# A change to a kernel

A Trainium2 kernel in raw Bass. Each change is traced through the code before it is run; then its result is given, and at the end why.

## The inputs

From the reference program:

~~~python
kernel_name = 'mk_audio_tower_d1_tok_audfeat256_r4_8f0d27'
~~~

The reference program's inputs, by name, type and shape:

~~~text
x: float32 [64, 1, 10240]
L0_tok_conv0_w: float32 [128, 1, 10]
L0_tok_conv0_b: float32 [128]
L0_tok_conv1_w: float32 [128, 128, 8]
L0_tok_conv1_b: float32 [128]
L0_tok_conv2_w: float32 [128, 128, 4]
L0_tok_conv2_b: float32 [128]
L0_tok_conv3_w: float32 [128, 128, 4]
L0_tok_conv3_b: float32 [128]
L0_tok_n0_w: float32 [128]
L0_tok_n0_b: float32 [128]
L0_tok_n1_w: float32 [128]
L0_tok_n1_b: float32 [128]
L0_tok_n2_w: float32 [128]
L0_tok_n2_b: float32 [128]
L0_tok_n3_w: float32 [128]
L0_tok_n3_b: float32 [128]
L0_tok_n4_w: float32 [128]
L0_tok_n4_b: float32 [128]
L0_tok_mlp_w1: float32 [128, 512]
L0_tok_mlp_b1: float32 [512]
L0_tok_mlp_w2: float32 [512, 512]
L0_tok_mlp_b2: float32 [512]
L0_tok_mlp_w3: float32 [512, 1]
L0_tok_mlp_b3: float32 [1]
L0_attn_Q: float32 [8, 32, 64]
L0_attn_K: float32 [8, 32, 64]
L0_attn_VO: float32 [8, 64, 64]
L0_ffn_hl_w: float32 [4, 16, 64]
L0_ffn_hl_b: float32 [4, 16]
L0_ffn_wq: float32 [4, 4, 16, 16]
L0_ffn_wk: float32 [4, 16, 16]
L0_ffn_wv: float32 [4, 16, 16]
L0_ffn_gate_w: float32 [4, 4, 64]
L0_ffn_gate_b: float32 [4, 4]
L0_ffn_ln_g: float32 [16]
L0_ffn_ln_b: float32 [16]
L0_ffn_fc1_w: float32 [16, 16]
L0_ffn_fc1_b: float32 [16]
L0_ffn_fc2_w: float32 [16, 16]
L0_ffn_fc2_b: float32 [16]
L0_ffn_fnorm_g: float32 [16]
L0_ffn_fnorm_b: float32 [16]
L0_ffn_fgate_w: float32 [4, 64]
~~~

## The kernel

This version passes the check below. Parts that the changes do not touch are left out, as marked.

~~~python
from contextlib import ExitStack
import numpy as np
import concourse.bass as bass
from concourse import mybir
F32 = mybir.dt.float32
BF16 = mybir.dt.bfloat16
F32R = mybir.dt.float32r
ALU = mybir.AluOpType
ACT = mybir.ActivationFunctionType
AX = mybir.AxisListType
P = 128
B = 64
C = 128
BANK = 512
# ... lines 15 to 23 left out
NGRP = B // G
WIN = K0 + 1
WROWS = 16
JW = P // WROWS
# ... lines 28 to 30 left out
GX = G * CH0
def ge(eng, sem, value):
    if not isinstance(value, int) or value > 0:
        eng.wait_ge(sem, value)
def mark(eng, sem):
    eng.sem_inc(sem, 1)
# ... lines 37 to 59 left out
class Weights:
    def __init__(self, area, sem):
        self.place = {}
        for entries, at in ((MLP_KEPT, 0), (MLP_RAW, size(MLP_KEPT)), (LATER, size(MLP_KEPT))):
            for name, parts, shape in entries:
                n = int(np.prod(shape))
                v = area[0:parts, at:at + n]
                self.place[name] = v.rearrange("p (a b) -> p a b", b=shape[1]) if len(shape) == 2 else v
                at += n
# ... lines 69 to 83 left out
def conv_phase(nc, sem, d, wts, feat, spare):
    with ExitStack() as ph:
        def tmp(name, shape, dt=F32):
            return ph.enter_context(nc.sbuf_tensor("cv_" + name, shape, dt))
# ... lines 88 to 94 left out
        NX = GX // P
        sdx = tmp("sdx", [P, NX * JW])
        rcx = tmp("rcx", [P, NX * JW])
        rows = tmp("rows", [P, NX * JW, WROWS])
# ... lines 99 to 119 left out
        cols = tmp("cols", [P, 9])
# ... lines 121 to 125 left out
        NT = BANK // P
# ... lines 127 to 134 left out
        pv = ph.enter_context(nc.psum_tensor("pv", [P, NT], F32))
        pr = ph.enter_context(nc.psum_tensor("pr", [P, BANK], F32))
# ... lines 137 to 155 left out
        s_poolmark, s_pemark, s_spmark = sem("s_poolmark"), sem("s_pemark"), sem("s_spmark")
# ... lines 157 to 181 left out
        def prev(i, t):
            at = [x[0] for x in slots(i)].index(t)
            if at > 0:
                return (i,) + slots(i)[at - 1]
# ... lines 186 to 195 left out
        def first_after(i, t, at):
            return t == min(x[0] for x in slots(i) if x[0] >= at)
# ... lines 198 to 222 left out
        def _(sp):
            sp.dma_start(xw[0][:, :], d["x"][:, 0, :]).then_inc(s_x, 16)
            for t, n in ((w0, "w0"), (wmask, "wmask"), (ident, "ident"), (cols, "cols"), (n0bw, "n0bw"),
# ... lines 226 to 233 left out
            with sp.Fori(0, NGRP // 2 - 1) as pair:
                for u in range(2):
                    sp.wait_ge(s_split, pair * 2 + (u + 1))
                    mark(sp, s_spmark)
# ... lines 238 to 240 left out
        def _(pool):
            def edges0(m, buf):
                pool.wait_ge(s_a0free, (m + 1) * NQ)
                mark(pool, s_poolmark)
# ... lines 245 to 247 left out
                for to, at in ((0, 4), (1, 3)):
                    pool.tensor_copy(h[:, :, to, 0:1], h[:, :, at, 0:1]).then_inc(s_halo0, 1)
                for to, at in ((e, e - 2), (e + 1, e - 3)):
                    pool.tensor_copy(h[:, :, to, M - 1:M], h[:, :, at, M - 1:M]).then_inc(s_halo0, 1)
            def edges(i, t, kind, part):
                pool.wait_ge(s_lo, n12_of(i, t))
                mark(pool, s_poolmark)
# ... lines 255 to 262 left out
            def spread(g):
# ... lines 264 to 266 left out
                mark(pool, s_poolmark)
                pool.tensor_copy(rows[:, :, 0:WROWS - 1], rcx[:, :].unsqueeze(2).broadcast_to((P, NX * JW, WROWS - 1))).then_inc(s_rows, 1)
            def split(g, u):
# ... lines 270 to 272 left out
                mark(pool, s_poolmark)
                pool.tensor_copy(xs[u][:, HI, :], xw[u][:, :]).then_inc(s_xhi, 1)
                pool.wait_ge(s_xhi, g + 1)
                mark(pool, s_poolmark)
# ... lines 277 to 288 left out
            pool.memset(rows[:, :, WROWS - 1:WROWS], 1.0)
# ... lines 290 to 297 left out
        def _(pe):
# ... lines 299 to 302 left out
            pe.matmul(pa[:, 2, 0:3], onesm[:, :], cols[:, 0:3], start=True, stop=True).then_inc(s_pprep, 1)
            def stat_z(g, u, sets):
                pe.wait_ge(s_x, (g + 1) * 16)
                if sets is not None:
# ... lines 307 to 310 left out
            def stat_v(g, sets):
                pe.wait_ge(s_zused, g + 1)
                if sets is not None:
# ... lines 314 to 317 left out
            def stat_t(g, sets):
                pe.wait_ge(s_rows, g + 1)
                if sets is not None:
                    pe.wait_ge(s_a0free, sets)
                mark(pe, s_pemark)
                for x in range(NX):
                    m = pe.transpose(pa[:, x // NT, (x % NT) * P:(x % NT + 1) * P],
                                     rows[:, x * JW:(x + 1) * JW, :].rearrange("p j r -> p (j r)"), ident[:, :])
                m.then_inc(s_tr, 1)
            def conv0(m, gp, s):
                x = xs[gp][:, :, s * CH0:(s + 1) * CH0]
# ... lines 329 to 338 left out
            def var(n, b):
# ... lines 340 to 342 left out
                for x in range(NT):
                    m = pe.matmul(pv[:, x:x + 1], sq[b][:, x * P:(x + 1) * P], vcol[:, :], start=True, stop=True)
# ... lines 345 to 350 left out
            def tile(i, u, t, kind, part, var_at=None, spread_at=None):
# ... lines 352 to 364 left out
                for at in range(total):
                    if at == var_at and prev(i, t):
                        var(n - 1, 1 - b)
                    if at == spread_at and prev(i, t):
                        spread(n - 1)
                    (a, c), k = PASSES[at // taps[kind]], at % taps[kind]
                    m = pe.matmul(pc[:, b, :], ws[:, a, first_tap[kind] + k, :], src[k][:, c], start=(at == 0), stop=(at == total - 1))
# ... lines 372 to 419 left out
        def _(act):
# ... lines 421 to 434 left out
            def deviation(n):
# ... lines 436 to 438 left out
                act.activation(sd[:, :], pv[:, :], ACT.Sqrt, bias=epsc[:, 0:1]).then_inc(s_sd, 1)
            def relu(i, t, kind, part, n, b):
# ... lines 441 to 443 left out
                act.activation(part_of(kind, part, HI), shaped(kind, yn[b][:, :]), ACT.Relu,
                               bias=cols[:, COL[kind][1]:COL[kind][1] + 1]).then_inc(s_relu, 1)
# ... lines 446 to 473 left out
        def _(dve):
# ... lines 475 to 492 left out
            dve.tensor_tensor(bc[:, :], cols[:, 0:3], pa[:, 2, 0:3], ALU.subtract)
# ... lines 494 to 524 left out
            def normalise(i, t, kind, part, n, b):
# ... lines 526 to 530 left out
                dve.scalar_tensor_tensor(yn[b][:, :], y[b][:, :], cols[:, g:g + 1], pr[:, :], ALU.mult,
                                         ALU.mult).then_inc(s_yn, 1)
            def finish(i, t, kind, part, n, b):
                dve.wait_ge(s_yn, n)
                bias = cols[:, COL[kind][1]:COL[kind][1] + 1]
# ... lines 536 to 598 left out
def mlp_phase(nc, sem, d, wts, feat, imp):
# ... lines 600 to 603 left out
    NT = B * T // BANK
    BT = BANK // T
    with ExitStack() as ph:
        def tmp(name, shape, dt=F32):
            return ph.enter_context(nc.sbuf_tensor("ml_" + name, shape, dt))
        w1, w2, w3, b12, b3 = (wts["mlp_" + n] for n in ("w1", "w2", "w3", "b12", "b3"))
# ... lines 610 to 619 left out
        p3 = ph.enter_context(nc.psum_tensor("ml_p3", [P, B], F32))
# ... lines 621 to 664 left out
        def _(act):
# ... lines 666 to 681 left out
            act.activation(imp[:, :], p3[:, :], ACT.Sigmoid, bias=b3[:, 0:1]).then_inc(s_sig, 1)
# ... lines 683 to 718 left out
def pool_phase(nc, sem, wts, feat, imp, tok):
    NB = BANK // TN
    NT = B // NB
    with ExitStack() as ph:
        def tmp(name, shape, dt=F32):
            return ph.enter_context(nc.sbuf_tensor("po_" + name, shape, dt))
        ident, upto, before, centre, iota, gb = (wts[n] for n in ("ident", "upto", "before", "centre", "iota", "n4"))
        one = tmp("one", [P, P])
        epsc = tmp("epsc", [P, 1])
        rsum = tmp("rsum", [P, B])
        cs = tmp("cs", [P, 2, B])
        share = [tmp(f"share{i}", [P, NB, TN]) for i in range(2)]
        wm = [tmp(f"wm{i}", [P, NB, TN]) for i in range(2)]
        XB = BANK // P
# ... lines 733 to 740 left out
        py = ph.enter_context(nc.psum_tensor("po_py", [P, 2, BANK], F32))
        pv = ph.enter_context(nc.psum_tensor("po_pv", [P, XB], F32))
        pr = ph.enter_context(nc.psum_tensor("po_pr", [P, BANK], F32))
# ... lines 744 to 769 left out
        def _(pe):
            wts.wait(pe)
            pe.wait_ge(s_imp, 1)
            pe.matmul(pr[:, 0:B], one[:, :], imp[:, :], start=True, stop=True).then_inc(s_sum, 1)
            pe.wait_ge(s_imp, 3)
            pe.matmul(pp[:, 0:B], upto[:, :], imp[:, :], start=True, stop=True)
            pe.matmul(pp[:, B:2 * B], before[:, :], imp[:, :], start=True, stop=True).then_inc(s_sum, 1)
            def body(it, r, has):
# ... lines 778 to 782 left out
                if has(3):
                    ge(pe, s_sq, j - 2)
                    ge(pe, s_dev, j - 3)
                    for x in range(XB):
                        m = pe.matmul(pv[:, x:x + 1], sq[1 - r][:, x * P:(x + 1) * P], vcol[:, :], start=True, stop=True)
# ... lines 788 to 808 left out
        def _(act):
            wts.wait(act)
            def body(it, r, has):
# ... lines 812 to 817 left out
                if has(3):
                    act.wait_ge(s_var, j - 2)
                    ge(act, s_diag, j - 3)
                    act.activation(sd[:, :], pv[:, :], ACT.Sqrt, bias=epsc[:, 0:1]).then_inc(s_dev, 1)
                if has(4):
# ... lines 823 to 825 left out
                    act.activation(dst, yn[r][:, :].rearrange("p (b n) -> p b n", n=TN), ACT.Relu, bias=gb[:, 1:2],
                                   scale=gb[:, 0:1]).then_inc(s_relu, 1)
# ... lines 828 to 834 left out
        def _(dve):
# ... lines 836 to 840 left out
            dve.reciprocal(rsum[:, :], pr[:, 0:B]).then_inc(s_imp, 1)
# ... lines 842 to 845 left out
            dve.tensor_copy(cs[:, :, :], pp[:, 0:2 * B].rearrange("p (a b) -> p a b", a=2)).then_inc(s_rec, 1)
# ... lines 847 to 874 left out
def layernorm(dve, act, s_v, s_a, count, x, out, work, stat, groups, width, eps):
# ... lines 876 to 890 left out
    def scalar():
# ... lines 892 to 894 left out
        act.activation(stat[:, 1, 0:groups], stat[:, 1, 0:groups], ACT.Sqrt, bias=eps, scale=1.0 / width).then_inc(s_a, 1)
    return vector, scalar
D = TN
H1, R1 = 8, 32
NH, NE, DH = 4, 4, 16
def norm_phase(nc, sem, name, tok, xn):
    with ExitStack() as ph:
        work = ph.enter_context(nc.sbuf_tensor(name + "_work", [P, B, D], F32))
        stat = ph.enter_context(nc.sbuf_tensor(name + "_stat", [P, 2, B], F32))
# ... lines 904 to 906 left out
        v, a = layernorm(nc.vector, nc.scalar, s_v, s_a, 0, tok[:, :, :], xn[:, :, 0:D], work[:, :, :], stat, B, D, epsc[:, 0:1])
# ... lines 908 to 916 left out
def attn_phase(nc, sem, wts, xn, tok):
    GB = BANK // P
    NG = B // GB
    HB = P // R1
    HG = H1 // HB
    QP = 1 + 2 * HG
    SCALE = 1.0 / float(np.sqrt(D))
    with ExitStack() as ph:
        def tmp(name, shape, dt=F32):
            return ph.enter_context(nc.sbuf_tensor("at_" + name, shape, dt))
        def bank(name, shape):
            return ph.enter_context(nc.psum_tensor("at_" + name, shape, F32))
# ... lines 929 to 932 left out
        kT = [tmp(f"kT{i}", [P, HG, HB, BANK]) for i in range(2)]
        mx = tmp("mx", [P, 2, H1])
        ex = [tmp(f"ex{i}", [P, HG, HB, P]) for i in range(2)]
        exT = [tmp(f"exT{i}", [P, HG, HB, P]) for i in range(2)]
# ... lines 937 to 939 left out
        pS = bank("pS", [P, HG, BANK])
        pT = bank("pT", [P, HG, BANK])
        pO = bank("pO", [P, HG, BANK])
        pM = bank("pM", [P, BANK])
        pR = bank("pR", [P, D])
        s_zero, s_xs, s_q, s_qev = (sem("at_" + n) for n in ("zero", "xs", "q", "qev"))
        s_pemark, s_poolmark = sem("at_pemark"), sem("at_poolmark")
        s_s, s_max, s_sub, s_exp, s_t, s_ev = (sem("at_" + n) for n in ("s", "max", "sub", "exp", "t", "ev"))
        s_pv, s_rs, s_ctx, s_ct, s_cev, s_pr, s_add = (sem("at_" + n) for n in ("pv", "rs", "ctx", "ct", "cev", "pr", "add"))
        PIECES = {(0, 1): 0, (1, 0): 1, (1, 1): 2, (2, 1): 3, (3, 0): 4}
        block = ph.enter_context(nc.Block())
        def before(it, r, slot):
            g = it * 2 + r // GB
            if isinstance(g, int) and g >= NG - 1:
                return QP * NG
            return (g + 1) * QP + sum(1 for at in PIECES if at < (r % GB, slot))
        def piece_at(it, r, slot):
            g = it * 2 + r // GB
            if isinstance(g, int) and g >= NG - 1:
                return None
            return PIECES.get((r % GB, slot))
        @block.gpsimd
        def _(pool):
            pool.tensor_copy(xs[:, :, :], xn[:, 0:GB, 0:D]).then_inc(s_xs, 1)
            with pool.Fori(1, NG) as g:
                pool.wait_ge(s_q, g * QP - (QP - 1))
                mark(pool, s_poolmark)
                pool.tensor_copy(xs[:, :, :], xn[:, bass.ds(g * GB, GB), 0:D]).then_inc(s_xs, 1)
        @block.tensor
        def _(pe):
            wts.wait(pe)
            def piece(g, k):
                if k == 0:
                    pe.wait_ge(s_xs, g + 1)
                    ge(pe, s_qev, g * QP)
                    mark(pe, s_pemark)
                    for b in range(GB):
                        m = pe.transpose(pM[0:D, b * P:(b + 1) * P], xs[:, b, :], ident[:, :])
                else:
                    pe.wait_ge(s_qev, g * QP + k)
                    m = pe.matmul(pM[:, :], wqk[:, k - 1, :], xT[:, :], start=True, stop=True)
                m.then_inc(s_q, 1)
            for k in range(QP):
                piece(0, k)
            def body(it, r, has):
                j, g, b4, gp = it * 8 + r, it * 2 + r // GB, r % GB, r // GB
                cols = slice(b4 * P, b4 * P + P)
                for hg in range(HG):
                    if has(0):
                        if b4 == 0 and hg == 0:
                            pe.wait_ge(s_qev, (g + 1) * QP)
                        ge(pe, s_sub, j * HG + (hg - 1))
                        pe.matmul(pS[:, hg, :], qT[gp][:, hg, cols], kT[gp][:, hg, :, cols],
                                  start=True, stop=True).then_inc(s_s, 1)
                    if has(1):
                        pe.wait_ge(s_exp, j * HG + (hg - 1))
# ... lines 996 to 999 left out
                    if hg == 0 and has(3):
                        pe.wait_ge(s_ctx, j - 2)
                        pe.wait_ge(s_qev, before(it, r, 0))
# ... lines 1003 to 1005 left out
                    if hg == 0 and has(2):
# ... lines 1007 to 1010 left out
                        for h in range(H1):
                            at = (h % HB) * (D + 1)
                            m = pe.matmul(pO[:, h // HB, at:at + D + 1], exT[r % 2][:, h // HB, h % HB, :], rhs,
                                          start=True, stop=True)
                        m.then_inc(s_pv, 1)
                    if has(0) and piece_at(it, r, hg) is not None:
                        ge(pe, s_cev, j - 2)
                        piece(g + 1, piece_at(it, r, hg))
# ... lines 1019 to 1024 left out
            steps(pe, B, 3, 8, body)
        @block.scalar
        def _(act):
            def take(g, k, gp):
                act.wait_ge(s_q, g * QP + (k + 1))
                if k == 0:
                    act.activation(xT[:, :], pM[0:D, :], ACT.Copy).then_inc(s_qev, 1)
                elif k <= HG:
                    act.activation(qT[gp][:, k - 1, :], pM[:, :], ACT.Copy).then_inc(s_qev, 1)
                else:
                    if isinstance(g, int) and g == 0:
                        act.wait_ge(s_zero, 1)
                    for i in range(HB):
                        rows = slice(R1 * i, R1 * i + R1)
                        m = act.activation(kT[gp][rows, k - 1 - HG, i, :], pM[rows, :], ACT.Copy)
                    m.then_inc(s_qev, 1)
            for k in range(QP):
                take(0, k, 0)
            act.wait_ge(s_zero, 2)
            def exp(j, hg, buf):
                act.wait_ge(s_sub, j * HG + (hg + 1))
                e = ex[buf][:, hg, :, :]
                act.activation(e, e, ACT.Exp, scale=SCALE).then_inc(s_exp, 1)
            def body(it, r, has):
                j, g, gp = it * 8 + r, it * 2 + r // GB, r // GB
                for hg in range(HG):
                    if has(1):
# ... lines 1052 to 1054 left out
                        ge(act, s_pv, j - 2)
                        act.activation(exT[1 - r % 2][:, hg, :, :], pT[:, hg, :].rearrange("p (i t) -> p i t", i=HB),
# ... lines 1057 to 1061 left out
                    if has(0) and hg == 1:
                        exp(j, 0, r % 2)
                    if has(0) and piece_at(it, r, hg) is not None:
                        take(g + 1, piece_at(it, r, hg), 1 - gp)
            steps(act, B, 3, 8, body)
        @block.vector
        def _(dve):
            for i in range(2):
                dve.memset(kT[i][:, :, :, :], 0.0).then_inc(s_zero, 1)
            def body(it, r, has):
                j = it * 8 + r
                for hg in range(HG):
                    if has(0):
                        dve.wait_ge(s_s, j * HG + (hg + 1))
                        sc = pS[:, hg, :].rearrange("p (i u) -> p i u", i=HB)
                        m = mx[:, r % 2, HB * hg:HB * (hg + 1)]
                        dve.tensor_reduce(m, sc, AX.X, ALU.max).then_inc(s_max, 1)
                        dve.wait_ge(s_max, j * HG + (hg + 1))
                        ge(dve, s_t, j * HG + (hg - 3))
                        dve.tensor_tensor(ex[r % 2][:, hg, :, :], sc, m.unsqueeze(2).broadcast_to((P, HB, P)),
                                          ALU.subtract).then_inc(s_sub, 1)
                    if hg == 0 and has(2):
                        dve.wait_ge(s_pv, j - 1)
                        o = pO[:, :, 0:HB * (D + 1)].rearrange("p h (i e) -> p h i e", i=HB)
                        q = rs[:, r % 2, :].rearrange("p (h i) -> p h i", h=HG)
                        dve.reciprocal(q, o[:, :, :, D:D + 1].rearrange("p h i e -> p h (i e)")).then_inc(s_rs, 1)
                        dve.wait_ge(s_rs, j - 1)
                        ge(dve, s_ct, j - 3)
                        dve.tensor_tensor(cx[r % 2][:, :, :].rearrange("p (h i) e -> p h i e", h=HG), o[:, :, :, 0:D],
                                          q.unsqueeze(3).broadcast_to((P, HG, HB, D)), ALU.mult).then_inc(s_ctx, 1)
                    if hg == 1 and has(3):
                        dve.wait_ge(s_pr, j - 2)
                        b = j - 3
                        t = tok[:, b, :] if isinstance(b, int) else tok[:, bass.ds(b, 1), :].rearrange("p a n -> p (a n)")
                        dve.tensor_tensor(t, t, pR[:, :], ALU.add).then_inc(s_add, 1)
            steps(dve, B, 3, 8, body)
def mix_phase(nc, sem, wts, xn, fx):
    GB = BANK // P
    NG = B // GB
    QP = 8
# ... lines 1102 to 1108 stand in the diff
        def tmp(name, shape, dt=F32):
            return ph.enter_context(nc.sbuf_tensor("mx_" + name, shape, dt))
        def bank(name, shape):
            return ph.enter_context(nc.psum_tensor("mx_" + name, shape, F32))
        ident, causal, hlw, hlbc, hlb = (wts[n] for n in ("ident", "causal", "hlw", "hlb_col", "hlb"))
        wqk, wv, selg, gateb = (wts[n] for n in ("ffq", "ffv", "selg", "gateb"))
        lng, lnb = wts["lng"], wts["lnb"]
        ident4 = tmp("ident4", [P, NE, P], BF16)
        causal4 = tmp("causal4", [P, NE, P], BF16)
        xs = tmp("xs", [P, GB, D])
        xT, sxT = tmp("xT", [D, BANK]), tmp("sxT", [P, BANK])
        qT = [tmp(f"qT{i}", [P, NE, BANK]) for i in range(2)]
        kT = [tmp(f"kT{i}", [P, BANK]) for i in range(2)]
        v1 = [tmp(f"v1_{i}", [P, GB, P]) for i in range(2)]
# ... lines 1123 to 1129 stand in the diff
        rs, gl = tmp("rs", [P, GB * NE, NH]), tmp("gl", [P, GB * NE, NH * NE])
        lg, wg = tmp("lg", [P, GB, NH * NE]), tmp("wg", [P, GB * NE, NH])
        top, tot = tmp("top", [P, GR]), tmp("tot", [P, GR])
        prod, half = tmp("prod", [P, GB, NE, D]), tmp("half", [P, GB, 2, D])
        fg, sqs = tmp("fg", [P, GB, D]), tmp("sqs", [P, GB, D])
        mean, istd = tmp("mean", [P, GR]), tmp("istd", [P, GR])
        resid, epsc = tmp("resid", [P, D]), tmp("epsc", [P, 1])
        pS = bank("pS", [P, NH, BANK])
        pT = bank("pT", [P, NE, P])
        pO = bank("pO", [P, BANK])
        pG = bank("pG", [P, BANK])
        pM = bank("pM", [P, BANK])
# ... lines 1142 to 1148 stand in the diff
        block = ph.enter_context(nc.Block())
        def piece_at(it, r, slot):
            g = it * 2 + r // GB
            if isinstance(g, int) and g >= NG - 1:
                return None
            return 2 * (r % GB) + slot
        def earlier(it, r, by):
            return it * 2 + (r - by) // GB, (r - by) // GB % 2, (r - by) % GB
        def group_at(it, r, has, lag):
            if not has(lag) or (r - lag) % GB:
                return None
            return it * 2 + (r - lag) // GB, (r - lag) // GB % 2
        def bound(v, top):
            return min(v, top) if isinstance(v, int) else v
        @block.gpsimd
        def _(pool):
            pool.tensor_copy(xs[:, :, :], xn[:, 0:GB, 0:D]).then_inc(s_xs, 1)
            def mixture(g, gp):
                pool.wait_ge(s_c, g * LINKS + 10)
                mark(pool, s_poolmark)
                pool.tensor_tensor(prod[:, :, :, :].rearrange("p b e (n d) -> p (b e) n d", d=DH),
                                   raw[gp][:, :, 0:D].rearrange("p k (n d) -> p k n d", d=DH),
                                   wg[:, :, :].unsqueeze(3).broadcast_to((P, GB * NE, NH, DH)), ALU.mult).then_inc(s_prod, 1)
                pool.wait_ge(s_prod, g + 1)
                mark(pool, s_poolmark)
                pool.tensor_tensor(half[:, :, :, :], prod[:, :, 0:2, :], prod[:, :, 2:4, :], ALU.add).then_inc(s_half, 1)
                pool.wait_ge(s_half, 2 * g + 1)
                mark(pool, s_poolmark)
                pool.tensor_tensor(half[:, :, 0, :], half[:, :, 0, :], half[:, :, 1, :], ALU.add).then_inc(s_half, 1)
                pool.wait_ge(s_half, 2 * g + 2)
                mark(pool, s_poolmark)
                pool.tensor_tensor(fg[:, :, :], half[:, :, 0, :], resid[:, :].unsqueeze(1).broadcast_to((P, GB, D)), ALU.add).then_inc(s_fg, 1)
            def body(it, r, has):
                g = it * 2 + r // GB
                if has(0) and r % GB == 0 and piece_at(it, r, 0) is not None:
                    pool.wait_ge(s_q, g * QP + 1)
                    mark(pool, s_poolmark)
# ... lines 1186 to 1192 stand in the diff
        @block.tensor
        def _(pe):
            wts.wait(pe)
            pe.wait_ge(s_prep, 2)
            def piece(g, k, gp):
                if k == KX:
                    pe.wait_ge(s_xs, g + 1)
                    ge(pe, s_qev, g * QP)
                    mark(pe, s_pemark)
                    for b in range(GB):
                        m = pe.transpose(pM[0:D, b * P:(b + 1) * P], xs[:, b, :], ident[:, :])
                else:
                    pe.wait_ge(s_qev, g * QP + k)
                    mark(pe, s_pemark)
                    if k == KSX:
                        m = pe.matmul(pM[:, :], hlw[:, :], xT[:, :], start=True, stop=True)
                    elif k == KV:
                        for b in range(GB):
                            m = pe.matmul(pM[:, b * P:(b + 1) * P], sxT[:, b * P:(b + 1) * P], wv[:, :], start=True, stop=True)
                    else:
                        m = pe.matmul(pM[:, :], wqk[:, NE if k == KK else k - KQ, :], sxT[:, :], start=True, stop=True)
                m.then_inc(s_q, 1)
            piece(0, KX, 0)
            pe.wait_ge(s_qev, 1)
            for n in range(NH):
                m = pe.matmul(pM[:, n * DH:(n + 1) * DH], xT[:, n * P:(n + 1) * P], hlw[:, n * HP:n * HP + DH], start=True, stop=True)
            m.then_inc(s_res, 1)
            pe.wait_ge(s_resid, 1)
            for k in range(1, QP):
                piece(0, k, 0)
            def scores(it, r):
                j, g, b4, gp = it * 8 + r, it * 2 + r // GB, r % GB, r // GB
                cols = slice(b4 * P, b4 * P + P)
                for n in range(NH):
                    if n % 2 == 0:
                        ge(pe, s_exp, 2 * j - 3 + n // 2)
                    pe.matmul(pS[:, n, :], ident4[:, 0, :], causal4[:, :, :].rearrange("p e t -> p (e t)"), start=True, stop=False)
                if b4 == 0:
                    pe.wait_ge(s_qev, g * QP + KV)
                for e in range(NE):
                    for n in range(NH):
                        rows = slice(n * HP, (n + 1) * HP)
                        m = pe.matmul(pS[:, n, e * P:(e + 1) * P], qT[gp][rows, e, cols], kT[gp][rows, cols],
                                      start=False, stop=(e == NE - 1))
                m.then_inc(s_s, 1)
            def scores_T(it, r):
# ... lines 1239 to 1265 stand in the diff
                if has(1):
                    scores_T(it, r)
                if has(0):
                    pe.wait_ge(s_max, 2 * j + 2)
# ... lines 1270 to 1278 stand in the diff
                if has(0) and piece_at(it, r, 1) is not None:
                    piece(g + 1, piece_at(it, r, 1), 1 - gp)
            steps(pe, B, LAG, 8, body)
        @block.scalar
        def _(act):
            wts.wait(act)
            def take(g, k, gp):
                act.wait_ge(s_q, g * QP + (k + 1))
                if k == KX:
                    act.activation(xT[:, :], pM[0:D, :], ACT.Copy).then_inc(s_qev, 1)
                elif k == KSX:
                    ge(act, s_msk, g)
                    act.activation(sxT[:, :], pM[:, :], ACT.Identity, bias=hlbc[:, 0:1]).then_inc(s_qev, 1)
                else:
                    dst = kT[gp][:, :] if k == KK else v1[gp][:, :, :].rearrange("p b n -> p (b n)") if k == KV else qT[gp][:, k - KQ, :]
                    act.activation(dst, pM[:, :], ACT.Copy).then_inc(s_qev, 1)
            for k in range(QP):
# ... lines 1296 to 1306 stand in the diff
                if has(0) and piece_at(it, r, 0) is not None:
                    take(g + 1, piece_at(it, r, 0), 1 - gp)
                if has(1):
# ... lines 1310 to 1326 stand in the diff
            steps(act, B, LAG, 8, body)
        @block.vector
        def _(dve):
            wts.wait(dve)
            blocks = (P, NE, P)
            dve.tensor_copy(ident4[:, :, :], ident[:, :].unsqueeze(1).broadcast_to(blocks)).then_inc(s_prep, 1)
            dve.tensor_copy(causal4[:, :, :], causal[:, :].unsqueeze(1).broadcast_to(blocks)).then_inc(s_prep, 1)
            dve.memset(mx[:, :, :], 0.0).then_inc(s_prep, 1)
            dve.memset(epsc[:, :], 1e-8)
            dve.wait_ge(s_prep, 3)
            dve.wait_ge(s_res, 1)
            dve.tensor_tensor(resid[:, :], pM[:, 0:D], hlb[:, :], ALU.add).then_inc(s_resid, 1)
            def zeros(g, gp):
                dve.wait_ge(s_qev, g * QP + KSX + 1)
                ge(dve, s_om, (g - 1) * GB)
                dve.tensor_scalar(mskT[gp][:, :], sxT[:, :], 0.0, None, ALU.not_equal).then_inc(s_msk, 1)
            zeros(0, 0)
            lv = lg[:, :, :].rearrange("p b (n f) -> p (b n) f", n=NH)
            fv = fg[:, :, :].rearrange("p b (n d) -> p (b n) d", d=DH)
            sv = sqs[:, :, :].rearrange("p b (n d) -> p (b n) d", d=DH)
            def link(g, k, ins):
                ins.then_inc(s_c, 1)
                dve.wait_ge(s_c, g * LINKS + k)
            def over(a, width):
                return a[:, :].unsqueeze(2).broadcast_to((P, GR, width))
            def logits(g, gp):
                dve.wait_ge(s_raw, (g + 1) * GB)
                link(g, 1, dve.reciprocal(rs[:, :, :], raw[gp][:, :, D:D + NH]))
                link(g, 2, dve.tensor_tensor(gl[:, :, :].rearrange("p k (n f) -> p k n f", n=NH),
                                             raw[gp][:, :, D + NH:WG].rearrange("p k (n f) -> p k n f", n=NH),
                                             rs[:, :, :].unsqueeze(3).broadcast_to((P, GB * NE, NH, NE)), ALU.mult))
                link(g, 3, dve.tensor_reduce(lg[:, :, :], gl[:, :, :].rearrange("p (b e) k -> p b k e", e=NE), AX.X, ALU.add))
                link(g, 4, dve.tensor_tensor(lg[:, :, :], lg[:, :, :], gateb[:, :].unsqueeze(1).broadcast_to((P, GB, NH * NE)), ALU.add))
                link(g, 5, dve.tensor_reduce(top[:, :], lv, AX.X, ALU.max))
                link(g, 6, dve.tensor_tensor(lv, lv, over(top, NE), ALU.subtract))
            def gates(g, gp):
                dve.wait_ge(s_e, g + 1)
                link(g, 7, dve.tensor_reduce(tot[:, :], lv, AX.X, ALU.add))
                link(g, 8, dve.reciprocal(tot[:, :], tot[:, :]))
                link(g, 9, dve.tensor_tensor(lv, lv, over(tot, NE), ALU.mult))
                link(g, 10, dve.tensor_tensor(wg[:, :, :].rearrange("p (b e) n -> p b e n", e=NE),
                                              lg[:, :, :].rearrange("p b (n e) -> p b e n", n=NH),
                                              rs[:, :, :].rearrange("p (b e) n -> p b e n", e=NE), ALU.mult))
            def centred(g, gp):
                dve.wait_ge(s_fg, g + 1)
                link(g, 11, dve.tensor_reduce(mean[:, :], fv, AX.X, ALU.add))
                link(g, 12, dve.tensor_scalar(mean[:, :], mean[:, :], 1.0 / DH, None, ALU.mult))
                link(g, 13, dve.tensor_tensor(fv, fv, over(mean, DH), ALU.subtract))
            def spread_of(g, gp):
                dve.wait_ge(s_sqs, g + 1)
                link(g, 14, dve.tensor_reduce(istd[:, :], sv, AX.X, ALU.add))
            def scaled(g, gp):
                dve.wait_ge(s_std, g + 1)
                link(g, 15, dve.reciprocal(istd[:, :], istd[:, :]))
                link(g, 16, dve.tensor_tensor(fv, fv, over(istd, DH), ALU.mult))
                link(g, 17, dve.tensor_tensor(fv, fv, lng.unsqueeze(1).broadcast_to((P, GR, DH)), ALU.mult))
                b = g * GB
                dst = fx[:, b:b + GB, 0:D] if isinstance(b, int) else fx[:, bass.ds(b, GB), 0:D]
                link(g, 18, dve.tensor_tensor(dst.rearrange("p b (n d) -> p b n d", d=DH), fg[:, :, :].rearrange("p b (n d) -> p b n d", d=DH),
                                              lnb.unsqueeze(1).unsqueeze(1).broadcast_to((P, GB, NH, DH)), ALU.add))
            def body(it, r, has):
                j, gp = it * 8 + r, r // GB
                cols = slice(r % GB * P, r % GB * P + P)
                def on(lag, work):
                    at = group_at(it, r, has, lag)
                    if at:
                        work(*at)
                if has(0):
                    dve.wait_ge(s_s, j + 1)
                    for p in range(2):
# ... lines 1397 to 1415 stand in the diff
def gain_bias(x, g, b):
    shape = (P, B * NH, DH)
    v = x.rearrange("p b (n d) -> p (b n) d", d=DH)
    return (lambda dve: dve.tensor_tensor(v, v, g[:, :].unsqueeze(1).broadcast_to(shape), ALU.mult),
            lambda dve: dve.tensor_tensor(v, v, b[:, :].unsqueeze(1).broadcast_to(shape), ALU.add))
def token_phase(nc, sem, name, wts, src, out, two, dram=None):
    GB = BANK // P
    NT = B // GB
    WO = D if two else NH
    with ExitStack() as ph:
        def tmp(n, shape):
            return ph.enter_context(nc.sbuf_tensor(name + n, shape, F32))
        def bank(n, shape):
            return ph.enter_context(nc.psum_tensor(name + n, shape, F32))
        ident, wa, ba, wb = wts["ident"], wts["fc1"], wts["fc1b"], wts["fc2" if two else "fgate"]
        bb = wts["fc2b"]
        GR = GB * NH
        mean = tmp("mean", [P, GR])
        hid = tmp("hid", [P, GB, D])
        lg = [tmp(f"lg{i}", [P, GB, NH]) for i in range(2)]
        top, tot = tmp("top", [P, GB]), tmp("tot", [P, GB])
        xs, fT, msk, hr, hT = ([tmp(f"{n}{i}", [P if n == "xs" else D, GB * D if n == "xs" else BANK]) for i in range(2)]
                               for n in ("xs", "fT", "msk", "hr", "hT"))
        pX, pH, pY = bank("pX", [D, 2, BANK]), bank("pH", [D, 2, BANK]), bank("pY", [P, 2, BANK])
        s_xs, s_t, s_fT, s_msk, s_h, s_hr, s_hT, s_y, s_out = (
            sem(name + n) for n in ("xs", "t", "fTs", "msks", "h", "hrs", "hTs", "y", "out"))
        block = ph.enter_context(nc.Block())
        s_pemark, s_poolmark = sem(name + "pemark"), sem(name + "poolmark")
        rhs_in, s_in = (hT, s_hT) if two else (fT, s_fT)
        s_c = sem(name + "c")
        s_top, s_e, s_tok, s_dma = sem(name + "top"), sem(name + "e"), sem(name + "tok"), sem(name + "dma")
        DEEP = 2
        LAG = 2 if two else 1
        if not two:
            @block.sync
            def _(sp):
                rows = dram.rearrange("b c n -> c b n")
                for j in range(NT):
                    sp.wait_ge(s_tok, j + 1)
                    sp.dma_start(rows[:, j * GB:(j + 1) * GB, :], out[:, j * GB:(j + 1) * GB, :]).then_inc(s_dma, 16)
                sp.wait_ge(s_dma, 16 * NT)
        @block.gpsimd
        def _(pool):
            def body(it, r, has):
                j = it * 2 + r
                if has(0):
                    ge(pool, s_t, j - 1)
                    mark(pool, s_poolmark)
# ... lines 1464 to 1468 left out
        def _(pe):
            wts.wait(pe)
            def body(it, r, has):
                j = it * 2 + r
                if has(0):
                    pe.wait_ge(s_xs, j + 1)
                    ge(pe, s_fT, j - 1)
                    mark(pe, s_pemark)
# ... lines 1477 to 1479 left out
                if two and has(1):
                    pe.wait_ge(s_fT, j)
                    ge(pe, s_hr, j - 2)
                    mark(pe, s_pemark)
                    pe.matmul(pH[:, 1 - r, :], wa[:, :], fT[1 - r][:, :], start=True, stop=True).then_inc(s_h, 1)
                if has(LAG):
                    u = (r - LAG) % 2
                    pe.wait_ge(s_in, j - (LAG - 1))
                    ge(pe, s_out, j - (LAG + 1))
# ... lines 1489 to 1494 left out
        def _(act):
            wts.wait(act)
            def body(it, r, has):
# ... lines 1498 to 1510 left out
                if not two and has(1):
                    act.wait_ge(s_out, j)
                    act.activation(lg[1 - r][:, :, :], lg[1 - r][:, :, :], ACT.Exp).then_inc(s_e, 1)
            steps(act, NT, DEEP, 2, body)
        @block.vector
        def _(dve):
            wts.wait(dve)
            def body(it, r, has):
# ... lines 1519 to 1528 left out
                def at(t, lag):
# ... lines 1530 to 1534 left out
                if two and has(2):
                    dve.wait_ge(s_y, j - 1)
                    h, x, done = hid[:, :, :], at(src, 2), (j - 2) * 5
                    hv = h.rearrange("p b (n d) -> p b n d", d=DH)
                    ov = at(out, 2).rearrange("p b (n d) -> p b n d", d=DH)
# ... lines 1540 to 1555 left out
                if not two and has(2):
                    dve.wait_ge(s_e, j - 1)
                    e, done = lg[r][:, :, :], (j - 2) * 4
                    x, t = at(src, 2), at(out, 2)
# ... lines 1560 to 1566 left out
def hidden_phase(nc, sem, wts, hx):
    GR = B * NH
    with ExitStack() as ph:
        def tmp(name, shape):
            return ph.enter_context(nc.sbuf_tensor("hi_" + name, shape, F32))
        epsc = tmp("eps", [P, 1])
        work = tmp("work", [P, B, D])
# ... lines 1574 to 1578 left out
        HALF = GR // 2
        @block.scalar
        def _(act):
            for i in range(2):
                rows = slice(i * HALF, (i + 1) * HALF)
                act.activation(wv[:, rows, :], hv[:, rows, :], ACT.Square).then_inc(s_a, 1)
            act.wait_ge(s_c, 3)
            act.activation(istd[:, :], istd[:, :], ACT.Sqrt, bias=epsc[:, 0:1], scale=1.0 / DH).then_inc(s_a, 1)
        @block.vector
        def _(dve):
            wts.wait(dve)
            dve.memset(epsc[:, :], 1e-8).then_inc(s_c, 1)
            for i in range(2):
                rows = slice(i * HALF, (i + 1) * HALF)
                dve.wait_ge(s_a, i + 1)
                dve.tensor_reduce(istd[:, rows], wv[:, rows, :], AX.X, ALU.add).then_inc(s_c, 1)
# ... lines 1595 to 1603 left out
def ffn_all(nc, sem, wts, tok, out):
    with ExitStack() as ph:
        def buf(name, shape):
            return ph.enter_context(nc.sbuf_tensor("f_" + name, shape, F32))
        xn = buf("xn", [P, B, D])
        sxs = buf("sxs", [P, B, D])
# ... lines 1610 to 1614 left out
def window_layout(x):
    xp = np.pad(x[:, 0, :], ((0, 0), (PAD0, PAD0)), mode="reflect")
    rows = np.zeros((P, NGRP, GX), dtype=x.dtype)
    for j in range(JW):
        for k in range(K0):
            first = j * S0 + k
            v = xp[:, first:first + JW * S0 * (CH0 - 1) + 1:JW * S0]
            v = v.reshape(B, L3, CH0 // L3).transpose(0, 2, 1)
            rows[WROWS * j + k] = v.reshape(NGRP, GX)
        rows[WROWS * j + K0] = 1.0
        rows[WROWS * j + ONE] = 1.0
    return rows
# ... lines 1627 to 1640 left out
def host_inputs(a):
# ... lines 1642 to 1644 left out
    out = {
# ... lines 1646 to 1652 left out
        "cols": np.stack([tok[n] for n in ("conv1_b", "conv2_b", "conv3_b", "n1_w", "n1_b", "n2_w", "n2_b",
# ... lines 1654 to 1679 left out
    at = np.arange(D) // DH * 32 + np.arange(D) % DH
    one = np.arange(NH) * 32 + DH
    out["hlw"] = np.zeros((D, P), dtype=f32)
    out["hlw"][:, at] = ffn["hl_w"].transpose(2, 0, 1).reshape(D, D)
    out["hlb_col"] = np.zeros((P, 1), dtype=f32)
    out["hlb_col"][at, 0] = ffn["hl_b"].reshape(D)
    out["hlb_col"][one, 0] = 1.0
    out["hlb"] = ffn["hl_b"].reshape(D)
    qk = np.zeros((P, NE + 1, P), dtype=f32)
    v = np.zeros((P, P), dtype=f32)
    v[one, one] = 1.0
    selg = np.zeros((P, NE, D + NH + NH * NE), dtype=f32)
    selg[at, :, np.arange(D)] = 1.0
    selg[one, :, D + np.arange(NH)] = 1.0
    for n in range(NH):
        rows = slice(32 * n, 32 * n + DH)
        for e in range(NE):
            qk[rows, e, rows] = ffn["wq"][n, e].T
            first = D + NH + n * NE
            selg[rows, e, first:first + NE] = ffn["gate_w"][n, :, e * DH:(e + 1) * DH].T
        qk[rows, NE, rows] = ffn["wk"][n].T
        qk[one[n], NE, one[n]] = -1.0
        v[rows, rows] = ffn["wv"][n].T
    out["ffq"], out["ffv"], out["selg"] = qk, v, selg
    out["gateb"] = ffn["gate_b"].reshape(NH * NE)
# ... lines 1705 to 1711 left out
def audio_tower(nc, d, out):
    with ExitStack() as ctx:
        marks = {}
        def sem(name):
            for engine in ("pemark", "poolmark", "spmark"):
                if name.endswith(engine):
                    if engine not in marks:
                        marks[engine] = ctx.enter_context(nc.semaphore(engine))
                    return marks[engine]
            return ctx.enter_context(nc.semaphore(name))
        tok = ctx.enter_context(nc.sbuf_tensor("tok", [P, B, TN], F32))
        area = ctx.enter_context(nc.sbuf_tensor("weights", [P, size(MLP_KEPT) + max(size(MLP_RAW), size(LATER))], F32))
        wts = Weights(area, sem)
        with ExitStack() as ph:
            feat = ph.enter_context(nc.sbuf_tensor("feat", [P, B * T], F32))
            imp = ph.enter_context(nc.sbuf_tensor("imp", [P, B], F32))
# ... lines 1728 to 1730 left out
        with ExitStack() as ph:
            xn = ph.enter_context(nc.sbuf_tensor("xn", [P, B, TN + 1], F32))
# ... lines 1733 to 1735 left out
def kernel(**inputs):
# ... lines 1737 to 1744 left out
    out = nc.dram_tensor("out", (B, C, TN), F32, kind="ExternalOutput").ap()
# ... lines 1746 to 1748 left out
~~~

## The check

Each version is built for the chip and then run in the instruction-level simulator with its race detector on. The run must end, and the outputs must be finite and agree with the reference within bounds. A version can fail by a data race, a semaphore race, a deadlock, NaN or inf, wrong values, a read of memory that it has not written, or a refusal by the build. The simulator fills memory that was never written with NaN and refuses most reads of bytes that still belong to an earlier tile. The race detector takes semaphore waits and drains, with what follows from them, as order. Queue order serves between TensorE's matmuls and transposes, except in the row-tile case below; on another engine it does not order a compute instruction's write after an earlier compute instruction's read, whatever the distance. It also counts as data races, when nothing orders them, two engines on one PSUM bank and 32-partition quadrant, reads included; two matmuls from different row tiles of one tiling mode into one bank and quadrant; and two Pool instructions in which different Q7 cores both read or both write the same 16 partitions, the cores being counted from each operand's start partition. A wait on an engine's compute instruction covers its earlier compute instructions. Most reads of SBUF or PSUM bytes last written under another tensor's name are refused, padding included.

## Change 1, to the kernel above

~~~diff
--- before.py
+++ after.py
@@ -1102,7 +1102,7 @@
     KX, KSX, KK, KQ, KV = 0, 1, 2, 3, 7
     HP = 32
     WG = D + NH + NH * NE
-    LAG = 7
+    LAG = 8
     SCALE = float(np.sqrt(DH))
     LINKS = 18
     with ExitStack() as ph:
@@ -1123,7 +1123,7 @@
         mskT = [tmp(f"mskT{i}", [P, BANK]) for i in range(2)]
         mx = tmp("mx", [P, NE, P])
         qA = tmp("qA", [P, NE, P])
-        exT = tmp("exT", [P, NH, BANK])
+        exT = [tmp(f"exT{i}", [P, NH, BANK]) for i in range(2)]
         om = tmp("om", [P, NE, P])
         raw = [tmp(f"raw{i}", [P, GB * NE, WG]) for i in range(2)]
         GR = GB * NH
@@ -1142,7 +1142,7 @@
         s_prep, s_xs, s_q, s_qev = (sem("mx_" + n) for n in ("prep", "xs", "q", "qev"))
         s_res, s_resid, s_msk = (sem("mx_" + n) for n in ("res", "resid", "msk"))
         s_s, s_max, s_t, s_qa, s_sT, s_exp = (sem("mx_" + n) for n in ("s", "max", "t", "qa", "sT", "exp"))
-        s_pv, s_om, s_gl, s_raw = (sem("mx_" + n) for n in ("pv", "om", "gl", "raw"))
+        s_mk, s_pv, s_om, s_gl, s_raw = (sem("mx_" + n) for n in ("mk", "pv", "om", "gl", "raw"))
         s_pemark, s_poolmark = sem("mx_pemark"), sem("mx_poolmark")
         s_c, s_e, s_sqs, s_std = (sem("mx_" + n) for n in ("c", "e", "sqs", "std"))
         s_prod, s_half, s_fg = (sem("mx_" + n) for n in ("prod", "half", "fg"))
@@ -1186,7 +1186,14 @@
                     b = (g + 1) * GB
                     src = xn[:, b:b + GB, 0:D] if isinstance(b, int) else xn[:, bass.ds(b, GB), 0:D]
                     pool.tensor_copy(xs[:, :, :], src).then_inc(s_xs, 1)
-                late = group_at(it, r, has, 7)
+                if has(1):
+                    j = it * 8 + r
+                    for p in range(2):
+                        x = exT[(r - 1) % 2][:, 2 * p:2 * p + 2, :].rearrange("p n (e s) -> p (n e) s", e=NE)
+                        pool.wait_ge(s_exp, 2 * j - 1 + p)
+                        mark(pool, s_poolmark)
+                        pool.affine_select(x, x, [[0, 2 * NE], [1, P]], ALU.is_ge, 0.0, base=0, channel_multiplier=-1).then_inc(s_mk, 1)
+                late = group_at(it, r, has, 8)
                 if late:
                     mixture(*late)
             steps(pool, B, LAG, 8, body)
@@ -1239,27 +1246,25 @@
                 g, gp, b4 = earlier(it, r, 1)
                 j = it * 8 + r
                 cols = slice(b4 * P, b4 * P + P)
-                for n in range(NH):
-                    if n % 2 == 0:
-                        pe.wait_ge(s_max, bound(2 * j + n // 2 + 1, 2 * B))
-                    pe.matmul(pS[:, n, :], causal4[:, 0, :], ident4[:, :, :].rearrange("p e s -> p (e s)"), start=True, stop=False)
+                pe.wait_ge(s_max, bound(2 * j + 2, 2 * B))
                 pe.wait_ge(s_qa, j)
                 for n in range(NH):
                     rows = slice(n * HP, (n + 1) * HP)
-                    m = pe.matmul(pS[:, n, :], kT[gp][rows, cols], qA[rows, :, :].rearrange("p e s -> p (e s)"), start=False, stop=True)
+                    m = pe.matmul(pS[:, n, :], kT[gp][rows, cols], qA[rows, :, :].rearrange("p e s -> p (e s)"), start=True, stop=True)
                 m.then_inc(s_sT, 1)
             def body(it, r, has):
                 j, g, gp = it * 8 + r, it * 2 + r // GB, r // GB
                 if has(0):
                     scores(it, r)
-                if has(2):
-                    g2, gp2, b2 = earlier(it, r, 2)
-                    if b2 == 0:
-                        pe.wait_ge(s_qev, g2 * QP + QP)
-                    pe.wait_ge(s_exp, 2 * j - 2)
-                    ge(pe, s_om, j - 2)
+                if has(3):
+                    g3, gp3, b3 = earlier(it, r, 3)
+                    if b3 == 0:
+                        pe.wait_ge(s_qev, g3 * QP + QP)
+                    pe.wait_ge(s_mk, 2 * j - 4)
+                    ge(pe, s_om, j - 3)
                     for n in range(NH):
-                        m = pe.matmul(pO[n * HP:(n + 1) * HP, :], v1[gp2][:, b2, n * HP:(n + 1) * HP], exT[:, n, :], start=True, stop=True)
+                        m = pe.matmul(pO[n * HP:(n + 1) * HP, :], v1[gp3][:, b3, n * HP:(n + 1) * HP], exT[(r - 3) % 2][:, n, :],
+                                      start=True, stop=True)
                     m.then_inc(s_pv, 1)
                 if has(0) and piece_at(it, r, 0) is not None:
                     piece(g + 1, piece_at(it, r, 0), 1 - gp)
@@ -1270,9 +1275,9 @@
                     for e in range(NE):
                         m = pe.transpose(pT[:, e, :], mx[:, e, :], ident[:, :])
                     m.then_inc(s_t, 1)
-                if has(2):
-                    pe.wait_ge(s_om, j - 1)
-                    ge(pe, s_raw, j - 2)
+                if has(3):
+                    pe.wait_ge(s_om, j - 2)
+                    ge(pe, s_raw, j - 3)
                     for e in range(NE):
                         m = pe.matmul(pG[:, e * WG:(e + 1) * WG], om[:, e, :], selg[:, e, :], start=True, stop=True)
                     m.then_inc(s_gl, 1)
@@ -1296,11 +1301,11 @@
                 take(0, k, 0)
             def body(it, r, has):
                 j, g, gp = it * 8 + r, it * 2 + r // GB, r // GB
-                at = group_at(it, r, has, 7)
+                at = group_at(it, r, has, 8)
                 if at:
                     act.wait_ge(s_c, at[0] * LINKS + 6)
                     act.activation(lg[:, :, :], lg[:, :, :], ACT.Exp).then_inc(s_e, 1)
-                at = group_at(it, r, has, 9)
+                at = group_at(it, r, has, 10)
                 if at:
                     act.wait_ge(s_c, at[0] * LINKS + 13)
                     act.activation(sqs[:, :, :], fg[:, :, :], ACT.Square).then_inc(s_sqs, 1)
@@ -1310,17 +1315,17 @@
                     act.wait_ge(s_sT, j)
                     for p in range(2):
                         ns = slice(2 * p, 2 * p + 2)
-                        act.activation(exT[:, ns, :], pS[:, ns, :], ACT.Exp, scale=SCALE).then_inc(s_exp, 1)
-                if has(2):
-                    g2, gp2, b2 = earlier(it, r, 2)
-                    act.wait_ge(s_gl, j - 1)
+                        act.activation(exT[(r - 1) % 2][:, ns, :], pS[:, ns, :], ACT.Exp, scale=SCALE).then_inc(s_exp, 1)
+                if has(3):
+                    g2, gp2, b2 = earlier(it, r, 3)
+                    act.wait_ge(s_gl, j - 2)
                     if b2 == 0:
                         ge(act, s_prod, g2 - 1)
                     act.activation(raw[gp2][:, b2 * NE:(b2 + 1) * NE, :], pG[:, 0:NE * WG].rearrange("p (e w) -> p e w", e=NE),
                                    ACT.Copy).then_inc(s_raw, 1)
                 if has(0) and piece_at(it, r, 1) is not None:
                     take(g + 1, piece_at(it, r, 1), 1 - gp)
-                at = group_at(it, r, has, 9)
+                at = group_at(it, r, has, 10)
                 if at:
                     act.wait_ge(s_c, at[0] * LINKS + 14)
                     act.activation(istd[:, :], istd[:, :], ACT.Sqrt, bias=epsc[:, 0:1], scale=1.0 / DH).then_inc(s_std, 1)
@@ -1397,19 +1402,19 @@
                         ns = slice(2 * p, 2 * p + 2)
                         dve.tensor_reduce(mx[:, :, :].rearrange("p e (n c) -> p n e c", c=HP)[:, ns, :, DH],
                                           pS[:, ns, :].rearrange("p n (e t) -> p n e t", e=NE), AX.X, ALU.max).then_inc(s_max, 1)
-                if has(2):
-                    g2, gp2, b2 = earlier(it, r, 2)
-                    dve.wait_ge(s_pv, j - 1)
+                if has(3):
+                    g2, gp2, b2 = earlier(it, r, 3)
+                    dve.wait_ge(s_pv, j - 2)
                     dve.tensor_tensor(om[:, :, :], pO[:, :].rearrange("p (e s) -> p e s", e=NE),
                                       mskT[gp2][:, b2 * P:(b2 + 1) * P].unsqueeze(1).broadcast_to(blocks), ALU.mult).then_inc(s_om, 1)
-                on(10, scaled)
-                on(6, logits)
-                on(7, gates)
-                on(9, spread_of)
+                on(11, scaled)
+                on(7, logits)
+                on(8, gates)
+                on(10, spread_of)
                 if has(0):
                     dve.wait_ge(s_t, j + 1)
                     dve.tensor_tensor(qA[:, :, :], qT[gp][:, :, cols], pT[:, :, :], ALU.add).then_inc(s_qa, 1)
-                on(8, centred)
+                on(9, centred)
                 if has(0) and r % GB == 1 and piece_at(it, r, 0) is not None:
                     zeros(it * 2 + r // GB + 1, 1 - gp)
             steps(dve, B, LAG, 8, body)
~~~

### Trace

1. The hunks in order.
- `LAG` goes from 7 to 8.
- `exT` becomes two `[P, NH, BANK]` buffers, adding 8 KiB per partition.
- A semaphore `s_mk` is added.
- Pool gains two in-place `affine_select` calls per step on `exT`, waiting on `s_exp` and raising `s_mk`. Its mixture moves from lag 7 to 8.
- `scores_T` loses its mask matmul into `pS`.
- The `pO` and `pG` matmuls move from lag 2 to 3.
- ACT writes alternating `exT`. Its `raw` copy moves to lag 3 and its group work to lags 8 and 10.
- DVE's `om` moves to lag 3 and its chain to lags 7 to 11. The `zeros` call at the end of the body is context and stays as it was.

2. Trip range. B = 64 and LAG = 8 give steps 0 to 71. The last `scaled` has lag 11. Group 15 starts at item 60, so it falls on step 71 (it=8, r=7), where `it * 2 + (r - by) // GB` = 16 + (-1) = 15. At step 11 (it=1, r=3) the group is 2 + (-2) = 0. The body of `steps` is left out, but the token phase calls it with depth equal to unroll (2, 2). The range agrees.

3. The mask. In `scores_T` the partitions are the columns of `kT`, which are keys, and the free axis is (e, s). The `affine_select` has pattern `[[0, 2 * NE], [1, P]]` and multiplier -1, so it keeps s - p >= 0, meaning key <= query. The view is `[P, 8, 128]`, which matches the pattern. The operand is SBUF on Pool, and the Trainium skill only bars PSUM there. The direction is causal.

4. Can the exponential of unmasked future scores overflow? The subtracted maximum covers only causal entries, so a future entry can have a positive exponent. The select replaces it by 0.0 rather than multiplying. Whether it reaches inf depends on data that are not printed. This stays a small possibility.

5. Is `exT[(r - 1) % 2]` overwritten while PV still reads it? At step j ACT writes item j-1's slot, which is also item j-3's slot. PE issues PV of item j-3 in step j before `scores_T(it, r)`, and ACT waits with `act.wait_ge(s_sT, j)`. The Trainium skill's TensorE page states that matmuls complete in program order, so that count covers PV. PV itself waited for `s_mk`, so the Pool accesses are covered as well. At j=3, PV waits for 2*3-4 = 2, which is both halves of item 0. Pool's wait `2 * j - 1 + p` at j=1 is 1 and then 2, matching the two exps of item 0. No race here.

6. The `pS` matmuls now begin with `start=True` from row tile n into bank n. Each head uses its own bank, and `scores` uses the same row tile in that bank. Both halves of `s_max` are waited for before the overwrite. Bank use closes.

7. `pO`, `om` and `pG` at lag 3. PV at step j waits `s_om >= j-3`, meaning items 0 to j-4 have been consumed. DVE waits `s_pv >= j-2`, the PV just issued. The gl matmul waits `s_om >= j-2`, produced by DVE in the same step, and `s_raw >= j-3`. These counts match one `om` increment per item.

8. `v1` reuse. Group g-1's last item 4g-1 now has its PV at step 4g+2. Its buffer is rewritten by `take(g + 1, 7, ...)` at the end of step 4g+3, behind a piece that PE issues later. It still fits.

9. `mskT` reuse is the other buffer read by the delayed `om`. The unchanged lines are `if has(0) and r % GB == 1 and piece_at(it, r, 0) is not None: zeros(it * 2 + r // GB + 1, 1 - gp)` and, inside `zeros`, `ge(dve, s_om, (g - 1) * GB)`. Can DVE satisfy that wait with the later `om`? The only increment of `s_om` is the `om` tensor_tensor on DVE itself.
- Step 1 (it=0, r=1): `zeros(1, 1)` asks for `s_om >= 0`, so `ge` emits nothing.
- Step 5 (it=0, r=5): `zeros(0*2 + 1 + 1, 0)` = `zeros(2, 0)` asks for `s_om >= (2-1)*4 = 4`.

Before the change, `om` ran under `has(2)`. By step 5 it had run in steps 2, 3, 4 and 5, which is 4 increments, so the wait passed. After the change it runs under `has(3)`, in steps 3, 4 and 5, which is 3 increments. The fourth comes in step 6, behind this wait on the same DVE queue. DVE therefore waits for its own later instruction.

10. A check on that count. Can `has(3)` be true earlier, or can another instruction raise `s_om`? At step 2 item j-3 = -1 does not exist, and `dve.wait_ge(s_pv, j - 2)` would be 0 there. PE and ACT only wait on `s_om` or never touch it. In general, at step 4g+1 the count is 4g-1 while the wait wants 4g. The block holds for every g >= 1 on any schedule.

11. What follows the block. DVE never reaches step 6, so `s_max` stays at 12 (six items). PE in step 6 issues scores and then stops in `scores_T` at `s_max >= 14`. ACT stops on `s_sT >= 6`, and Pool stops on `s_exp`. No engine can release DVE.

12. Remaining DVE order. `logits` at lag 7 waits `s_raw >= (g+1)*4`, filled by ACT at step 4g+6. `gates` at lag 8 waits on an ACT Exp at the start of the same step, and `centred` at lag 9 waits on Pool's mixture of the step before. None of these blocks before step 5.

13. Weighing. The overflow in step 4 depends on data, and the 8 KiB of extra space cannot be totalled from the printed lines. The self-wait in step 9 is certain and comes in the first eight steps: `s_om` holds at 3 and 4 is demanded. The forecast is that the mix phase hangs, with DVE stuck in `zeros(2, 0)`.

Verdict before the run: it deadlocks (chance of passing: 3 in 100).

### Result

The version deadlocked.

~~~text
DeadlockException: Deadlock detected!
simulate(): machine quiescent with 29 timeline(s) still parked — deadlock:
  core 0 I-11245: parked on SemWait { wait: SyncWait { sync_type: semaphore, id: 208, ant_name: Some("mx_sT"), wait_mode: sem_ge_imm, wait_value: Some(6), wait_reg: None }, receive_overhead_ns: 8 }
  core 0 I-11669: parked on SemWait { wait: SyncWait { sync_type: semaphore, id: 212, ant_name: Some("mx_om"), wait_mode: sem_ge_imm, wait_value: Some(4), wait_reg: None }, receive_overhead_ns: 7 }
[cut]
~~~

## Trying a fix

Trace step 9 found it: the `mx_om` wait for 4 is DVE's in `zeros(2, 0)`; `mx_sT` 6 is ACT at step 6, per step 11. The message is cut. The group's `zeros` must follow the fourth `om`, so move it one step, keeping the `mskT` guard.

~~~diff
--- before.py
+++ after.py
@@ -1416,5 +1416,5 @@
                     dve.tensor_tensor(qA[:, :, :], qT[gp][:, :, cols], pT[:, :, :], ALU.add).then_inc(s_qa, 1)
                 on(9, centred)
-                if has(0) and r % GB == 1 and piece_at(it, r, 0) is not None:
+                if has(0) and r % GB == 2 and piece_at(it, r, 0) is not None:
                     zeros(it * 2 + r // GB + 1, 1 - gp)
             steps(dve, B, LAG, 8, body)
~~~

At step 4G-2, `om` has run 4G-4 times, exactly what `zeros(G)` demands. The mask is first read at step 4G+3, and ACT asks for that `s_msk` count only at step 4G, before replacing `sxT`. Space is unchanged. Remaining risks are the left-out body of `steps` under lag 11 and a fault in the new Pool masking that the deadlock hid; the printed counts show neither. Chance of passing: 87 in 100.

The patched version failed with a data race.

~~~text
PsumBankConflict: PSUM bank conflict (core 0): PE WRITE(mx_pS) and the earlier Activation READ(mx_pS) both use PSUM bank 0, partitions 0-31, and nothing orders them: the earlier instruction is Activation instruction #1608 and engine PE is only synchronized with Activation instructions through #1607. Two engines may not access one 2048-byte PSUM bank within the same 32-partition quadrant at the same time, reads included and whether or not their bytes overlap (here partitions 0-127 on Activation and 0-127 on PE): the bank is one single-ported RAM per partition and the hardware does not arbitrate. On trn2 the NEFF runs to completion and NRT reports TRAINIUM_NC_ERROR_TYPE_PSUM_COLLISION (NRT_EXEC_COMPLETED_WITH_ERR, code 1004), a colliding read can return corrupted data and a colliding Activation or DVE write is mostly dropped; measured for every pairing of a PE write, an Activation read or write and a DVE read or write in one block, clean across quadrants and across banks. Order the two with a semaphore wait, or put them on different banks. (neuron-cc's scheduler fences such pairs, in a
~~~

### A second try, on top of the first

The first fault is gone and the longer run reaches one it hid. PE writes `mx_pS` bank 0 with no order after Activation #1608; its waits reach only #1607. Inside the item range `scores` waits for `s_exp` up to 2j-2 before `scores_T` writes `pS`. At step 64 `has(0)` is false, so `scores` does not run, and the last `scores_T` overwrites what the exps of item 62 read. Their count is 126; PE last asked `s_exp` for 124 at step 63, and `s_mk` 2*64-4 = 124 covers item 61 only. #1608 is therefore likely item 62's first exp. The change set this off by replacing the lag-2 `pe.wait_ge(s_exp, 2 * j - 2)`. The wait belongs in `scores_T`, the writer, where it holds with or without `scores`.

~~~diff
--- before.py
+++ after.py
@@ -1248,4 +1248,5 @@
                 cols = slice(b4 * P, b4 * P + P)
                 pe.wait_ge(s_max, bound(2 * j + 2, 2 * B))
+                ge(pe, s_exp, 2 * j - 2)
                 pe.wait_ge(s_qa, j)
                 for n in range(NH):
~~~

The count 2j-2 names both exps of item j-2, which ACT issues in step j-1 from a `scores_T` already issued, so no cycle arises. At step 1 it is 0 and emits nothing; at step 64 it is 126 of 128. Elsewhere `scores` already asked for it. The other drain steps keep their `s_om`, `s_raw` and `s_mk` waits. What remains is a value fault from the unmasked exponentials, or a left-out line. Chance of passing: 88 in 100.

The patched version passed the check.

The first run confirms that the deadlock is gone, and the second that the order for `pS` closes; neither was on a chip. The patch cures both faults and takes back no part of the change; `zeros` only runs one step later. The added wait is new order only at step 64. The second cause's "covers item 61 only" is loose to the point of error: `s_mk` at 124 covers items 0 to 61. The first forecast missed the `pS` fault.

## Why change 1 failed

The rule for the deadlock comes from the code: an engine that runs its queue in order cannot pass a wait for a count that only its own later instruction raises. Before the change `om` ran at steps 2 to 5, so the fourth increment stood ahead of the guard. The wait can never be met, so a chip would hang too (not run).

The rule for the second fault is the check's: two engines on one PSUM bank and quadrant need an order between them, reads included. The Trainium skill's PSUM page says that the hardware does not arbitrate such a pair and reports `PSUM_COLLISION`. Before the change the PV block waited for the exps of item j-2 ahead of `scores_T` in every step from step 2 on, step 64 included.

The trace in hindsight. The forecast of a deadlock was right, and step 9 decided it with the correct count, 3 against 4. Step 11's parked waits agree with the message.

Step 6 ends in a false conclusion, "Bank use closes". Its sentence that both halves of `s_max` are waited for is true, but that count covers DVE's reads of `pS`, not ACT's of item 62. At step 64 `scores_T` asks `s_max` for 128, which was met in step 63, so that wait adds no order there. The run after the first try showed this race, which the deadlock had hidden, and the patched version passes with the `s_exp` wait in `scores_T`.

Step 2 rested on the unseen body of `steps`, and so does the reading that `has(0)` is false at step 64. The pass of the patched version leaves no support for the overflow doubt of step 4 or the space doubt of step 13.

To carry over. When a pipeline stage is delayed by a step, recount every unchanged wait on that stage's semaphore, above all those on the engine that raises it. For a wait that the move weakens, check also the drain steps, where other stages may no longer supply the order.
